# A change to a kernel

A Trainium2 kernel in raw Bass. Each change is traced through the code before it is run; then its result is given, and at the end why.

## The inputs

The reference program's inputs, by name, type and shape:

~~~text
x: float32 [64, 128, 256]
ctx_1024: float32 [64, 128, 256]
L0_xattn_igate_w: float32 [4, 768]
L0_xattn_igate_b: float32 [4]
L0_xattn_fgate_w: float32 [4, 768]
L0_xattn_fgate_b: float32 [4]
L0_xattn_out_w: float32 [256]
L0_ffn_weight: float32 [256, 256]
L1_xattn_Wq: float32 [256, 256]
L1_xattn_Wkv: float32 [256, 512]
L1_ffn_w_gate: float32 [1024, 256]
L1_ffn_w_up: float32 [1024, 256]
L1_ffn_w_down: float32 [256, 1024]
~~~

## The kernel

This version passes the check below. Parts that the changes do not touch are left out, as marked.

~~~python
from contextlib import ExitStack
import concourse.bass as bass
from concourse import mybir
P = 128
B = 64
E = 256
NH = 4
DH = E // NH
EC = E // P
GB = 4
NG = B // GB
INNER = 1024
IC = INNER // P
AUG = DH + 1
VG = E + 2 * NH + NH
BANKS = 8
LN_EPS = 1e-5
NORM_EPS = 1e-8
Q_EPS = 1e-5
ROUND = 12582912.0
ALU = mybir.AluOpType
ACT = mybir.ActivationFunctionType
AX = mybir.AxisListType
F32 = mybir.dt.float32
F16 = mybir.dt.float16
BF16 = mybir.dt.bfloat16
STAGES = ("GA", "T1", "F0", "QK", "MB", "DX", "T2", "SC", "TQ", "U", "WT", "O", "TT", "VG")
NEW, MID, OLD = {"TQ", "TT", "VG"}, {"GA", "MB", "QK", "DX", "U"}, {"T1", "F0", "T2", "SC", "WT", "O"}
USES = {"TT": 2, "GA": 1, "MB": 1}
def uses(groups):
    return [(s, i) for s in STAGES if any(s in g for g in groups) for i in range(USES.get(s, GB))]
FIRST, SECOND, BODY, NEXT, LAST = (uses(g) for g in ((NEW,), (NEW, MID), (NEW, MID, OLD), (MID, OLD), (OLD,)))
ROUNDS = len(BODY) // BANKS
assert len(BODY) % BANKS == 0
class Banks:
    def __init__(self, order, start, before):
        count = [sum(1 for i in range(start) if i % BANKS == k) for k in range(BANKS)]
        self.at = {}
        for i, use in enumerate(order):
            k = (start + i) % BANKS
            count[k] += 1
            self.at[use] = (k, count[k] + before)
    def __call__(self, stage, i=0):
        return self.at[(stage, i)]
def build(nc, x, ctx_in, ig_w, ig_b, fg_w, fg_b, out_w, w0, wq, wkv, w_gate, w_up, w_down, out):
    with ExitStack() as ctx:
        def sb(name, shape, dt=F32):
            return ctx.enter_context(nc.sbuf_tensor(name, shape, dt))
        def sem(name):
            return ctx.enter_context(nc.semaphore(name))
        ps = [ctx.enter_context(nc.psum_tensor(f"bank{k}", [P, 512], F32)) for k in range(BANKS)]
# ... lines 52 to 54 left out
        before = sb("before", [P, P])
# ... lines 56 to 58 left out
        unpick = sb("unpick", [96, 16, P], BF16)
        below = sb("below", [P, 2])
        magic = sb("magic", [P, 1])
        WX = sb("WX", [P, EC, VG])
        WGQ = sb("WGQ", [P, EC, 2 * NH])
        gate_bias = sb("gate_bias", [P, 2 * NH])
        GT = sb("GT", [P, EC, E])
        W0T = sb("W0T", [P, EC, E])
        WGU = sb("WGU", [P, EC, 2, INNER], BF16)
        WD = sb("WD", [P, IC, E], BF16)
        head_scale = sb("head_scale", [P, E])
# ... lines 70 to 80 left out
        xg = sb("xg", [P, 2, GB, E])
        cg = sb("cg", [P, 2, GB, E])
        qn = sb("qn", [P, GB, E])
# ... lines 84 to 87 left out
        spl = [sb(f"spl{p}", [96, 2, P], BF16) for p in range(2)]
# ... lines 89 to 96 left out
        am = sb("am", [96, 2, P])
        ncs = sb("ncs", [96, P])
        r1 = sb("r1", [96, 2, P])
        r2 = sb("r2", [96, 2, P])
        hi_b = sb("hi_b", [96, 2, P], BF16)
        mid_b = sb("mid_b", [96, 2, P], BF16)
        mT = sb("mT", [16, P])
        D = sb("D", [P, GB, NH, P])
        C = sb("C", [P, GB, NH, P])
        us = sb("us", [P, GB, NH, AUG])
# ... lines 107 to 112 left out
        hr = sb("hr", [P, 16])
        hh = sb("hh", [P, GB, E])
        x1 = sb("x1", [P, GB, E])
        x2 = sb("x2", [P, GB, E])
        x3 = sb("x3", [P, GB, E])
        nrm = sb("nrm", [P, GB, E])
        x1T = sb("x1T", [P, GB, E])
        x2T = sb("x2T", [P, GB, E])
        negmax = sb("negmax", [P, GB])
        esum = sb("esum", [P, GB])
        einv = sb("einv", [P, GB])
        ew = sb("ew", [P, GB, P])
        ewT = sb("ewT", [P, GB, P])
        st = [sb(f"st{i}", [P, GB, 6]) for i in range(3)]
        mv = [sb(f"mv{i}", [P, GB, 2]) for i in range(3)]
        ve = [sb(f"ve{i}", [P, GB]) for i in range(3)]
        rs = [sb(f"rs{i}", [P, GB]) for i in range(3)]
        full = [sem(f"full{k}") for k in range(BANKS)]
        clear = [sem(f"clear{k}") for k in range(BANKS)]
# ... lines 132 to 139 left out
        x_in = [sem(f"x_in{p}") for p in range(2)]
# ... lines 141 to 144 left out
        veps = [sem(f"veps{i}") for i in range(3)]
        rstd = [sem(f"rstd{i}") for i in range(3)]
        qn_ready = sem("qn_ready")
        nrm_ready = [sem(f"nrm_ready{i}") for i in range(2)]
        d_exp = sem("d_exp")
        d_cut = sem("d_cut")
        u_copied = sem("u_copied")
# ... lines 152 to 154 left out
        h_out = sem("h_out")
        h_scaled = sem("h_scaled")
        hchain = sem("hchain")
        x1_ready = sem("x1_ready")
# ... lines 159 to 161 left out
        gstep = sem("gstep")
        g_exp = sem("g_exp")
        g_log = sem("g_log")
        g_ready = sem("g_ready")
        am_copied = sem("am_copied")
        am_ready = sem("am_ready")
        sstep = sem("sstep")
        spl_ready = sem("spl_ready")
# ... lines 170 to 174 left out
        FB = 4
# ... lines 176 to 223 left out
        def hold(name, eng, semaphore, value):
            eng.wait_ge(semaphore, value)
            eng.sem_inc(held[name], 1)
        block = ctx.enter_context(nc.Block())
        def grp(t, g):
            return t[bass.ds(g * GB, GB), :, :].rearrange("b s e -> s b e")
        def schedule(eng, turn):
            turn(Banks(FIRST, 0, 0), 0, None, None, 0)
            turn(Banks(SECOND, len(FIRST), 0), 1, 0, None, 1)
            start = len(FIRST) + len(SECOND)
            with eng.Fori(0, NG // 2 - 1) as j:
                for p in range(2):
                    z = 2 * j + p
                    turn(Banks(BODY, start, z * ROUNDS), z + 2, z + 1, z, p)
            turn(Banks(NEXT, start, (NG - 2) * ROUNDS), None, NG - 1, NG - 2, 0)
            turn(Banks(LAST, start + len(NEXT), (NG - 2) * ROUNDS), None, None, NG - 1, 1)
        def feed_forward(eng, turn):
            turn(0, 0, True, False)
            with eng.Fori(0, NG // 4 - 1) as j:
                for p in range(4):
                    turn(4 * j + p + 1, (p + 1) % 4, False, False)
            for g in range(NG - 3, NG):
                turn(g, g % 4, False, g == NG - 1)
        @block.sync
        def _(sp):
# ... lines 249 to 256 left out
            sp.dma_start(raw[:, 4:6, :], w0.rearrange("(c p) n -> p c n", p=P)).then_inc(wload[2], 16)
            sp.dma_start(xg[:, 0, :, :], grp(x, 0)).then_inc(x_in[0], 16)
            sp.dma_start(cg[:, 0, :, :], grp(ctx_in, 0)).then_inc(c_in[0], 16)
            sp.wait_ge(wpe, 4)
# ... lines 261 to 267 left out
            def store(g):
                sp.wait_ge(x3_ready, GB * g + GB)
                sp.dma_start(grp(out, g), x3[:, :, :]).then_inc(x_out, 16)
            def load(g, p):
                sp.wait_ge(vaug_ready, GB * (g - 1))
                sp.dma_start(cg[:, p, :, :], grp(ctx_in, g)).then_inc(c_in[p], 16)
            def load_x(g, p):
                sp.wait_ge(x1_ready, GB * (g - 1))
                sp.dma_start(xg[:, p, :, :], grp(x, g)).then_inc(x_in[p], 16)
            sp.dma_start(xg[:, 1, :, :], grp(x, 1)).then_inc(x_in[1], 16)
            sp.dma_start(cg[:, 1, :, :], grp(ctx_in, 1)).then_inc(c_in[1], 16)
            load(2, 0)
# ... lines 280 to 294 left out
            def turn(g, p, first, last):
                if not first and not (isinstance(g, int) and g + 3 >= NG):
                    q = (p + 3) % 4
                    sp.dma_start(fx[q], grp(out, g + 3)).then_inc(f_in[q], 16)
                sp.wait_ge(fclear[7], FB * g + FB + 1)
                sp.dma_start(grp(out, g), fo[p % 2][:, :, :]).then_inc(f_out[p % 2], 16)
# ... lines 301 to 304 left out
        def _(pe):
# ... lines 306 to 347 left out
            def turn(bank, n, m, z, p):
                q = 1 - p
                def open_(stage, i=0):
                    k, value = bank(stage, i)
                    pe.wait_ge(clear[k], value)
                    return ps[k]
                def shut(mm, stage, i=0):
                    mm.then_inc(full[bank(stage, i)[0]], 1)
                def moved(stage, i=0):
                    k, value = bank(stage, i)
                    pe.wait_ge(clear[k], value + 1)
                for stage in STAGES:
                    if (stage, 0) not in bank.at:
                        continue
                    if stage == "QK":
                        pe.wait_ge(g_log, m + 1)
                        for pair in range(GB // 2):
                            o = [open_("QK", 2 * pair + odd) for odd in range(2)]
                            for i in range(GB):
# ... lines 367 to 373 left out
                    if stage == "DX":
                        pe.wait_ge(spl_ready, m + 1)
                        for b in range(GB):
                            o = open_("DX", b)
# ... lines 378 to 384 left out
                    if stage == "TQ":
                        for b in range(GB):
                            o = open_("TQ", b)
                            pe.wait_ge(qn_ready, GB * n + b + 1)
                            if b == 0:
                                pe.wait_ge(c_in[p], 8 * (n - p) + 16)
# ... lines 391 to 394 left out
                                                  cg[:, p, b, c * P:(c + 1) * P], ident[:, :])
                            shut(mm, "TQ", b)
                    if stage == "TT":
                        moved("TQ", GB - 1)
                        for r in range(EC):
                            o = open_("TT", r)
                            for c in range(EC):
# ... lines 402 to 405 left out
                    if stage == "VG":
                        for b in range(GB):
                            o = open_("VG", b)
                            for c in range(EC):
                                pe.matmul(o[:, 0:VG], qcT[p][:, EC + c, b, :], WX[:, c, :],
                                          start=(c == 0), stop=False, skip_group_check=True)
                            for c in range(EC):
# ... lines 413 to 478 left out
            def quant_t(i, s, p):
                pe.wait_ge(f_q, i + 1)
                pe.wait_ge(fclear[bTq], i + 1)
                for c in range(EC):
                    mm = pe.transpose(psh[bTq][:, c * P:(c + 1) * P], fq[:, p, s % FB, c * P:(c + 1) * P], ident_h[:, :])
                mm.then_inc(ffull[bTq], 1)
            def gate_up(i, s):
                pe.wait_ge(fclear[bTq], i + 2)
                for half in range(2):
                    for which, k in ((0, bG[half]), (1, bU[half])):
                        pe.wait_ge(fclear[k], i + 1)
                        for c in range(EC):
                            mm = pe.matmul(ps[k][:, :], fqT[:, s % 2, c, :],
                                           WGU[:, c, which, half * 512:(half + 1) * 512],
                                           start=(c == 0), stop=(c == EC - 1))
                        mm.then_inc(ffull[k], 1)
            def product_rows(i, s):
                pe.wait_ge(f_hq, i + 1)
                for half in range(2):
                    k = bH[half]
                    pe.wait_ge(fclear[k], i + 1)
                    for c in range(4):
                        cc = 4 * half + c
                        mm = pe.transpose(psh[k][:, c * P:(c + 1) * P], fhq[:, s % 2, cc * P:(cc + 1) * P], ident_h[:, :])
                    mm.then_inc(ffull[k], 1)
            def down(i, s):
                pe.wait_ge(fclear[bO], i + 1)
                for cc in range(IC):
                    if cc % 4 == 0:
                        pe.wait_ge(fclear[bH[cc // 4]], i + 2)
                    mm = pe.matmul(ps[bO][:, 0:E], fhT[:, s % 2, cc * P:(cc + 1) * P], WD[:, cc, :],
                                   start=(cc == 0), stop=(cc == IC - 1))
                mm.then_inc(ffull[bO], 1)
            quant_t(0, 0, 0)
            def ffn_turn(g, p, first, last):
                for s in range(FB):
                    i = FB * g + s
                    gate_up(i, s)
                    if s < FB - 1:
                        quant_t(i + 1, s + 1, p % 2)
                    elif not last:
                        quant_t(i + 1, 0, 1 - p % 2)
                    if s > 1 or not first:
                        product_rows(i - 2, s + 2)
                    if s > 2 or not first:
                        down(i - 3, s + 1)
# ... lines 525 to 531 left out
        def _(act):
# ... lines 533 to 558 left out
            def turn(bank, n, m, z, p):
                q = 1 - p
                def filled(stage, i=0):
                    k, value = bank(stage, i)
                    act.wait_ge(full[k], value)
                    return ps[k], clear[k]
                for stage in STAGES:
                    if (stage, 0) not in bank.at:
                        continue
                    if stage == "GA":
                        o, done = filled("GA")
                        act.activation(ncs[:, :], o[0:96, P:2 * P], ACT.Copy)
                        act.activation(am[:, 0, :], o[0:96, 0:P], ACT.Copy).then_inc(done, 1)
                    if stage in ("T1", "T2"):
                        for b in range(GB):
                            o, done = filled(stage, b)
                            act.activation((x1T if stage == "T1" else x2T)[:, b, :], o[:, 0:E], ACT.Copy).then_inc(done, 1)
                    if stage == "MB":
                        o, done = filled("MB")
                        act.activation(thr[q][:, :], o[:, 0:16], ACT.Exp).then_inc(done, 1)
                    if stage == "DX":
                        for b in range(GB):
                            o, done = filled("DX", b)
                            act.activation(D[:, b, :, :], o[:, :].rearrange("p (h s) -> p h s", h=NH),
                                           ACT.Exp).then_inc(done, 1)
                    if stage == "SC":
                        for b in range(GB):
                            o, done = filled("SC", b)
                            act.wait_ge(maxed, GB * z + b + 1)
                            act.activation(ew[:, b, :], o[:, 0:P], ACT.Exp, bias=negmax[:, b:b + 1],
                                           accum_out=esum[:, b:b + 1]).then_inc(done, 1)
                    if stage == "TQ":
                        for b in range(GB):
                            o, done = filled("TQ", b)
                            act.activation(qcT[p][:, :, b, :], o[:, :].rearrange("p (c s) -> p c s", c=4),
                                           ACT.Copy).then_inc(done, 1)
                    if stage == "U":
                        for b in range(GB):
                            o, done = filled("U", b)
                            v = o[:, 0:NH * AUG].rearrange("p (h d) -> p h d", h=NH)
                            act.activation(us[:, b, :, :], v, ACT.Copy)
                            act.activation(usq[:, b, :, :], v[:, :, 0:DH], ACT.Square).then_inc(done, 1)
                    if stage == "WT":
                        for b in range(GB):
                            o, done = filled("WT", b)
                            act.activation(ewT[:, b, :], o[:, 0:P], ACT.Copy).then_inc(done, 1)
                    if stage == "TT":
                        for r in range(EC):
                            o, done = filled("TT", r)
                            act.activation(keyT[p][:, r, :], o[:, :], ACT.Copy).then_inc(done, 1)
                    if stage == "VG":
                        for b in range(GB):
                            o, done = filled("VG", b)
                            act.activation(vg[p][:, b, :], o[:, 0:VG], ACT.Copy).then_inc(done, 1)
                        act.wait_ge(gstep, 4 * n + 3)
                        act.activation(gexp[:, :, :], gabs[:, :, :], ACT.Exp, scale=-1.0).then_inc(g_exp, 1)
                        act.wait_ge(g_exp, n + 1)
                        act.activation(glog[:, :, :], gexp[:, :, :], ACT.Ln, bias=1.0).then_inc(g_log, 1)
            schedule(act, turn)
            act.sem_inc(phase1, 1)
            act.wait_ge(phase1, 2)
            def filled2(k, i):
                act.wait_ge(ffull[k], i + 1)
            def quantised_t(i, s):
                filled2(0, i)
                act.activation(fqT[:, s % 2, :, :], ps[0][:, :].bitcast(BF16)[:, 0:E].rearrange("p (c t) -> p c t", c=EC),
                               ACT.Copy).then_inc(fclear[0], 1)
            def silu(i, s, p):
                for half in range(2):
                    k = 1 + 2 * half
                    filled2(k, i)
                    act.activation(fsil[:, s % 2, half, :], ps[k][:, :], ACT.Silu,
                                   scale=fback[:, p, s % FB, 0:1]).then_inc(fclear[k], 1)
            def scale_product(i, s):
                act.wait_ge(f_hs, i + 1)
                act.activation(fhr[:, s % 2, :], fh[:, s % 2, :], ACT.Identity, scale=hscale[:, s % FB:s % FB + 1],
                               bias=magic[:, 0:1]).then_inc(f_hr, 1)
            def product_t(i, s):
                for half in range(2):
                    k = 5 + half
                    filled2(k, i)
                    act.activation(fhT[:, s % 2, half * 512:(half + 1) * 512], ps[k][:, :].bitcast(BF16)[:, 0:512],
                                   ACT.Copy).then_inc(fclear[k], 1)
            def scale_rows(g):
                act.wait_ge(f_sc, 3 * g + 3)
                for b in range(FB):
                    act.activation(fr[:, b, :], fn[:, b, :], ACT.Identity, scale=fs127[:, b:b + 1],
                                   bias=magic[:, 0:1]).then_inc(f_r, 1)
            scale_rows(0)
            quantised_t(0, 0)
            def ffn_turn(g, p, first, last):
                for s in range(FB):
                    i = FB * g + s
                    silu(i, s, p % 2)
                    if s or not first:
                        scale_product(i - 1, s + 3)
                    if s < FB - 1 or not last:
                        quantised_t(i + 1, s + 1)
                    if s > 1 or not first:
                        product_t(i - 2, s + 2)
                    if s == 2 and not last:
                        scale_rows(g + 1)
# ... lines 661 to 665 left out
        def _(pool):
# ... lines 667 to 670 left out
            pool.memset(before[:, :], 1.0)
            pool.memset(minus_half[:, :], -0.5)
            pool.memset(magic[:, :], ROUND)
            pool.memset(ones[:, :], 1.0)
            pool.memset(pick[:, :, :], 0.0)
            pool.memset(unpick[:, :, :], 0.0)
            pool.memset(nlf[:, :, :], 0.0)
# ... lines 678 to 684 left out
            pool.memset(below[0:32, 0:1], 0.0)
            pool.memset(below[0:64, 1:2], 0.0).then_inc(sel0, 1)
            pool.wait_ge(sel0, 2)
            for c in range(EC):
# ... lines 689 to 699 left out
            pool.affine_select(out=before[:, :], in_=before[:, :], compare_op=ALU.is_gt, fill=0.0,
                               base=0, pattern=[[1, P]], channel_multiplier=-1).then_inc(consts, 1)
            for m, v in ((pick, 1.0), (unpick, -1.0)):
                for k in range(3):
                    pool.affine_select(out=m[:, :, :], in_=m[:, :, :], compare_op=ALU.not_equal, fill=v,
                                       base=-32 * k, pattern=[[-1, 16], [0, P]],
                                       channel_multiplier=1).then_inc(sel0, 1)
                    n += 1
                    pool.wait_ge(sel0, n)
            pool.sem_inc(ready, 1)
            def power(i, group):
                pool.wait_ge(veps[i], group + 1)
                pool.tensor_tensor(rs[i][:, :], ve[i][:, :], minus_half[:, 0:GB], ALU.pow).then_inc(rstd[i], 1)
            def turn(bank, n, m, z, p):
                q = 1 - p
                if m is not None:
                    hold("pool", pool, am_ready, m + 1)
                    pool.tensor_copy(hi_b[:, :, :], am[:, :, :]).then_inc(sstep, 1)
                    source, part, rest = am, hi_b, r1
                    for k in range(2):
                        hold("pool", pool, sstep, 6 * m + 3 * k + 1)
                        pool.tensor_scalar(rest[:, :, :], part[:, :, :], below[0:96, k:k + 1], None,
                                           ALU.mult).then_inc(sstep, 1)
                        pool.wait_ge(sstep, 6 * m + 3 * k + 2)
                        pool.tensor_tensor(rest[:, :, :], rest[:, :, :], source[:, :, :], ALU.add).then_inc(sstep, 1)
                        hold("pool", pool, sstep, 6 * m + 3 * k + 3)
                        if k == 0:
                            pool.tensor_copy(mid_b[:, :, :], r1[:, :, :]).then_inc(sstep, 1)
                            source, part, rest = r1, mid_b, r2
                    pool.tensor_copy(spl[q][:, :, :], r2[:, :, :]).then_inc(spl_ready, 1)
                if z is not None:
                    power(2, z)
                if n is not None:
                    power(0, n)
                if m is not None:
                    for b in range(GB):
                        k, value = bank("DX", b)
                        hold("pool", pool, clear[k], value + 1)
                        pool.affine_select(out=D[:, b, :, :], in_=D[:, b, :, :], compare_op=ALU.is_ge, fill=0.0,
                                           base=0, pattern=[[0, NH], [1, P]],
                                           channel_multiplier=-1).then_inc(d_cut, 1)
                    pool.wait_ge(h_var, m + 1)
                    pool.tensor_tensor(hr[:, :], hv[:, :], minus_half[:, :], ALU.pow).then_inc(h_rstd, 1)
                    for b in range(GB):
                        pool.wait_ge(h_out, m + 1)
                        pool.tensor_tensor(hh[:, b, :], hh[:, b, :], head_scale[:, :], ALU.mult).then_inc(h_scaled, 1)
                    power(1, m)
                if n is not None:
                    for b in range(GB):
                        k, value = bank("VG", b)
                        pool.wait_ge(clear[k], value + 1)
                        mean = vg[p][:, b, E + 2 * NH:VG].unsqueeze(2).broadcast_to([P, NH, DH])
                        pool.tensor_tensor(vaug[p][:, b, :, 0:DH], cg[:, p, b, :].rearrange("p (h d) -> p h d", h=NH),
                                           mean, ALU.subtract).then_inc(vaug_ready, 1)
            schedule(pool, turn)
            def ffn_pow(g):
                pool.wait_ge(f_ve, g + 1)
                pool.tensor_tensor(frs[:, :], fve[:, :], minus_half[:, 0:FB], ALU.pow).then_inc(f_rs, 1)
            def ffn_round(i, s):
                pool.wait_ge(f_hr, i + 1)
                pool.tensor_tensor(fhq[:, s % 2, :], fhr[:, s % 2, :], magic[:, 0:1].broadcast_to([P, INNER]),
                                   ALU.subtract).then_inc(f_hq, 1)
            def ffn_round_x(g, p):
                for b in range(FB):
                    pool.wait_ge(f_r, FB * g + b + 1)
                    pool.tensor_tensor(fq[:, p, b, :], fr[:, b, :], magic[:, 0:1].broadcast_to([P, E]),
                                       ALU.subtract).then_inc(f_q, 1)
            ffn_pow(0)
            ffn_round_x(0, 0)
            def ffn_turn(g, p, first, last):
                for s in range(FB):
                    if s == 3 and not last:
                        ffn_round_x(g + 1, 1 - p % 2)
                    if s or not first:
                        ffn_round(FB * g + s - 1, s + 3)
                    if s == 0 and not last:
                        ffn_pow(g + 1)
# ... lines 777 to 779 left out
        def _(dve):
# ... lines 781 to 783 left out
            def link(ins):
                chain[0] += 1
                ins.then_inc(hstep, 1)
                dve.wait_ge(hstep, chain[0])
# ... lines 788 to 813 left out
            def statistics(i, src, group):
                for b in range(GB):
                    dve.bn_stats(st[i][:, b, :], src[:, b, :]).then_inc(stats[i], 1)
                hold("dve", dve, stats[i], GB * group + GB)
                for b in range(GB):
                    dve.bn_aggr(mv[i][:, b, :], st[i][:, b, :]).then_inc(aggr[i], 1)
                dve.wait_ge(aggr[i], GB * group + GB)
                dve.tensor_scalar(ve[i][:, :], mv[i][:, :, 1], LN_EPS, 64.0 if i == 0 else 1.0,
                                  ALU.add, ALU.mult).then_inc(veps[i], 1)
            def normalise(i, dst, src, group, done):
                dve.wait_ge(rstd[i], group + 1)
                for b in range(GB):
                    dve.tensor_scalar(dst[:, b, :], src[:, b, :], mv[i][:, b, 0:1], rs[i][:, b:b + 1],
                                      ALU.subtract, ALU.mult).then_inc(done, 1)
            def turn(bank, n, m, z, p):
                q = 1 - p
                def filled(stage, i=0):
                    k, value = bank(stage, i)
                    dve.wait_ge(full[k], value)
                    return ps[k], clear[k]
                def moved(stage, i):
                    k, value = bank(stage, i)
                    dve.wait_ge(clear[k], value + 1)
                if m is not None:
                    moved("GA", 0)
                    dve.tensor_tensor_scan(out=am[:, 1, :], data0=am[:, 0, :], data1=am[:, 0, :], initial=-3.0e38,
                                           op0=ALU.max, op1=ALU.max).then_inc(am_ready, 1)
                    dve.wait_ge(am_ready, m + 1)
                    dve.tensor_tensor(mT[:, :], ncs[0:16, :], am[0:16, 1, :], ALU.subtract).then_inc(m_ready, 1)
                if n is not None:
                    dve.wait_ge(x_in[p], 8 * (n - p) + 16)
                    statistics(0, xg[:, p, :, :], n)
                if z is not None:
                    for b in range(GB):
                        o, done = filled("F0", b)
                        dve.scalar_tensor_tensor(out=x2[:, b, :], in0=o[:, 0:E], scalar=mean_abs[:, 0:1],
                                                 in1=x1[:, b, :], op0=ALU.mult, op1=ALU.add).then_inc(done, 1)
                    moved("F0", GB - 1)
                    statistics(2, x2, z)
                    normalise(2, nrm, x2, z, nrm_ready[1])
                if n is not None:
                    normalise(0, qn, xg[:, p, :, :], n, qn_ready)
                if m is not None:
                    for i in range(GB):
                        pair, odd = i // 2, i % 2
                        if odd == 0:
                            dve.wait_ge(d_cut, GB * m + 2 * pair + 2)
                        o, done = filled("QK", i)
                        view = [t[:, 2 * pair:2 * pair + 2, odd::2, :] for t in (C, D)]
                        dve.tensor_tensor(view[0], o[:, :].rearrange("p (b h s) -> p b h s", b=2, h=2),
                                          view[1], ALU.mult).then_inc(done, 1)
                if z is not None:
                    for b in range(GB):
                        k, value = bank("SC", b)
                        dve.wait_ge(full[k], value)
                        dve.tensor_reduce(negmax[:, b:b + 1], ps[k][:, 0:P], AX.X, ALU.max,
                                          negate=True).then_inc(maxed, 1)
                    moved("SC", GB - 1)
                    dve.reciprocal(einv[:, :], esum[:, :]).then_inc(inved, 1)
                if m is not None:
                    for b in range(GB):
                        moved("U", b)
                        dve.tensor_reduce(hvar[:, 4 * b:4 * b + 4], usq[:, b, :, :], AX.X, ALU.add).then_inc(u_copied, 1)
                    sums = us[:, :, :, DH:AUG].rearrange("p b h o -> p (b h o)")
                    dve.scalar_tensor_tensor(out=hn[:, :], in0=sums, scalar=-1.0, in1=sums,
                                             op0=ALU.mult, op1=ALU.max).then_inc(hchain, 1)
                    dve.wait_ge(hchain, 5 * m + 1)
                    dve.tensor_tensor(he[:, :], hn[:, :], thr[q][:, :], ALU.max).then_inc(hchain, 1)
                    dve.wait_ge(hchain, 5 * m + 2)
                    dve.tensor_scalar(hn[:, :], he[:, :], NORM_EPS, 1e18, ALU.add, ALU.min).then_inc(hchain, 1)
                    dve.wait_ge(hchain, 5 * m + 3)
                    dve.scalar_tensor_tensor(out=he[:, :], in0=hn[:, :], scalar=LN_EPS * DH, in1=hn[:, :],
                                             op0=ALU.mult, op1=ALU.mult).then_inc(hchain, 1)
                    dve.wait_ge(hchain, 5 * m + 4)
                    dve.wait_ge(u_copied, GB * m + GB)
                    dve.tensor_tensor(hsum[:, :], hvar[:, :], he[:, :], ALU.add).then_inc(hchain, 1)
                    dve.wait_ge(hchain, 5 * m + 5)
                    dve.tensor_scalar(hv[:, :], hsum[:, :], 1.0 / DH, None, ALU.mult).then_inc(h_var, 1)
                if z is not None:
                    dve.wait_ge(inved, z + 1)
                    if not isinstance(z, int) or z > 0:
                        dve.wait_ge(x_out, 16 * z)
                    for b in range(GB):
                        o, done = filled("O", b)
                        dve.scalar_tensor_tensor(out=x3[:, b, :], in0=o[:, 0:E], scalar=einv[:, b:b + 1],
                                                 in1=x2[:, b, :], op0=ALU.mult, op1=ALU.add).then_inc(done, 1)
                    moved("O", GB - 1)
                    dve.sem_inc(x3_ready, GB)
                if m is not None:
                    dve.wait_ge(h_rstd, m + 1)
                    for b in range(GB):
                        i = dve.tensor_tensor(hh[:, b, :].rearrange("p (h d) -> p h d", h=NH), us[:, b, :, 0:DH],
                                              hr[:, 4 * b:4 * b + 4].unsqueeze(2).broadcast_to([P, NH, DH]), ALU.mult)
                    i.then_inc(h_out, 1)
                    for b in range(GB):
                        dve.wait_ge(h_scaled, GB * m + b + 1)
                        dve.tensor_tensor(x1[:, b, :], xg[:, q, b, :], hh[:, b, :], ALU.add).then_inc(x1_ready, 1)
                    dve.wait_ge(x1_ready, GB * m + GB)
                    statistics(1, x1, m)
                    normalise(1, nrm, x1, m, nrm_ready[0])
                if n is not None:
                    moved("VG", GB - 1)
                    dve.tensor_tensor(gates[:, :, :], vg[p][:, :, E:E + 2 * NH],
                                      gate_bias[:, :].unsqueeze(1).broadcast_to([P, GB, 2 * NH]),
                                      ALU.add).then_inc(gstep, 1)
                    dve.wait_ge(gstep, 4 * n + 1)
                    dve.tensor_scalar(gneg[:, :, :], gates[:, :, NH:], -1.0, None, ALU.mult).then_inc(gstep, 1)
                    dve.wait_ge(gstep, 4 * n + 2)
                    dve.tensor_tensor(gabs[:, :, :], gates[:, :, NH:], gneg[:, :, :], ALU.max).then_inc(gstep, 1)
                    rep = [P, 3, GB, NH]
                    dve.tensor_copy(igr[:, :, 0:16].rearrange("p k (b h) -> p k b h", b=GB),
                                    gates[:, :, 0:NH].unsqueeze(1).broadcast_to(rep)).then_inc(g_ready, 1)
                    dve.tensor_scalar(gneg[:, :, :], gneg[:, :, :], 0.0, None, ALU.max).then_inc(gstep, 1)
                    dve.wait_ge(gstep, 4 * n + 4)
                    dve.wait_ge(g_log, n + 1)
                    dve.tensor_tensor(nlf[:, :, 0:16].rearrange("p k (b h) -> p k b h", b=GB),
                                      gneg[:, :, :].unsqueeze(1).broadcast_to(rep),
                                      glog[:, :, :].unsqueeze(1).broadcast_to(rep), ALU.add).then_inc(g_ready, 1)
            schedule(dve, turn)
            dve.sem_inc(phase1, 1)
            def ffn_norm(g, p, step):
                if step == 0:
# ... lines 936 to 941 left out
                    dve.wait_ge(f_mv, GB * g + GB)
                    dve.tensor_scalar(fve[:, :], fmv[:, :, 1], LN_EPS, None, ALU.add).then_inc(f_ve, 1)
                if step == 1:
                    dve.wait_ge(f_rs, g + 1)
# ... lines 946 to 963 left out
            def ffn_mul(i, s, p):
                for half in range(2):
                    k = 2 + 2 * half
                    dve.wait_ge(ffull[k], i + 1)
                    dve.wait_ge(fclear[k - 1], i + 2)
                    ins = dve.scalar_tensor_tensor(out=fh[:, s % 2, half * 512:(half + 1) * 512], in0=ps[k][:, :],
                                             scalar=fback[:, p, s % FB, 1:2], in1=fsil[:, s % 2, half, :],
                                             op0=ALU.mult, op1=ALU.mult)
                    ins.then_inc(fclear[k], 1)
                dve.wait_ge(fclear[4], i + 2)
                dve.tensor_reduce(hmax[:, s % FB:s % FB + 1], fh[:, s % 2, :], AX.X, ALU.max,
                                  apply_absolute_value=True).then_inc(f_hm, 1)
            def row_scale(i, s):
                dve.wait_ge(f_hm, i + 1)
                dve.tensor_scalar(hback[:, s % FB:s % FB + 1], hmax[:, s % FB:s % FB + 1], Q_EPS, None,
                                  ALU.max).then_inc(fsc2, 1)
            def row_inverse(i, s):
                dve.wait_ge(fsc2, 3 * i + 1)
                dve.reciprocal(hinv[:, s % FB:s % FB + 1], hback[:, s % FB:s % FB + 1]).then_inc(fsc2, 1)
                dve.tensor_scalar(hmax[:, s % FB:s % FB + 1], hback[:, s % FB:s % FB + 1], down_scale[:, 0:1], None,
                                  ALU.mult).then_inc(fsc2, 1)
                dve.wait_ge(fsc2, 3 * i + 2)
                dve.tensor_scalar(hscale[:, s % FB:s % FB + 1], hinv[:, s % FB:s % FB + 1], 127.0, None,
                                  ALU.mult).then_inc(f_hs, 1)
            def ffn_out(i, s, g, p):
                if s % FB == 0 and (not isinstance(g, int) or g > 1):
                    dve.wait_ge(f_out[p % 2], 8 * (g - p % 2))
                dve.wait_ge(ffull[7], i + 1)
                dve.wait_ge(fsc2, 3 * i + 3)
                dve.scalar_tensor_tensor(out=fo[p % 2][:, s % FB, :], in0=ps[7][:, 0:E],
                                         scalar=hmax[:, s % FB:s % FB + 1], in1=fx[p][:, s % FB, :],
                                         op0=ALU.mult, op1=ALU.add).then_inc(fclear[7], 1)
# ... lines 996 to 1015 left out
_INS = ['x', 'ctx_1024', 'L0_xattn_igate_w', 'L0_xattn_igate_b', 'L0_xattn_fgate_w', 'L0_xattn_fgate_b',
        'L0_xattn_out_w', 'L0_ffn_weight', 'L1_xattn_Wq', 'L1_xattn_Wkv', 'L1_ffn_w_gate', 'L1_ffn_w_up',
        'L1_ffn_w_down']
_OUTS = [((64, 128, 256), 'float32')]
def kernel(**inputs):
# ... lines 1021 to 1026 left out
    for name in _INS:
        a = _np.ascontiguousarray(inputs[name])
        arrays[f"in_{name}_dram"] = a
        args.append(nc.dram_tensor(f"in_{name}_dram", a.shape, _mybir.dt.from_np(a.dtype), kind="ExternalInput").ap())
    for i, (shape, dtype) in enumerate(_OUTS):
        dt = _mybir.dt.from_np(_np.dtype(dtype))
        args.append(nc.dram_tensor(f"out_{i}_dram", shape, dt, kind="ExternalOutput").ap())
# ... lines 1034 to 1037 left out
~~~

## The check

Each version is built for the chip and then run in the instruction-level simulator with its race detector on. The run must end, and the outputs must be finite and agree with the reference within bounds. A version can fail by a data race, a semaphore race, a deadlock, NaN or inf, wrong values, a read of memory that it has not written, or a refusal by the build. The simulator fills memory that was never written with NaN and refuses most reads of bytes that still belong to an earlier tile.

## Change 1, to the kernel above

~~~diff
--- before.py
+++ after.py
@@ -24,8 +24,8 @@
 F32 = mybir.dt.float32
 F16 = mybir.dt.float16
 BF16 = mybir.dt.bfloat16
-STAGES = ("GA", "T1", "F0", "QK", "MB", "DX", "T2", "SC", "TQ", "U", "WT", "O", "TT", "VG")
-NEW, MID, OLD = {"TQ", "TT", "VG"}, {"GA", "MB", "QK", "DX", "U"}, {"T1", "F0", "T2", "SC", "WT", "O"}
+STAGES = ("GA", "T1", "F0", "MB", "DX", "QK", "T2", "SC", "U", "WT", "O", "TQ", "VG", "TT")
+NEW, MID, OLD = {"TQ", "TT", "VG"}, {"GA", "MB", "DX", "QK", "U"}, {"T1", "F0", "T2", "SC", "WT", "O"}
 USES = {"TT": 2, "GA": 1, "MB": 1}
 def uses(groups):
     return [(s, i) for s in STAGES if any(s in g for g in groups) for i in range(USES.get(s, GB))]
@@ -59,6 +59,7 @@
         unpick = sb("unpick", [96, 16, P], BF16)
         below = sb("below", [P, 2])
         magic = sb("magic", [P, 1])
+        zero = sb("zero", [P, 4])
         WX = sb("WX", [P, EC, VG])
         WGQ = sb("WGQ", [P, EC, 2 * NH])
         gate_bias = sb("gate_bias", [P, 2 * NH])
@@ -97,7 +98,6 @@
         am = sb("am", [96, 2, P])
         ncs = sb("ncs", [96, P])
         r1 = sb("r1", [96, 2, P])
-        r2 = sb("r2", [96, 2, P])
         hi_b = sb("hi_b", [96, 2, P], BF16)
         mid_b = sb("mid_b", [96, 2, P], BF16)
         mT = sb("mT", [16, P])
@@ -118,6 +118,7 @@
         nrm = sb("nrm", [P, GB, E])
         x1T = sb("x1T", [P, GB, E])
         x2T = sb("x2T", [P, GB, E])
+        shift = sb("shift", [P, GB])
         negmax = sb("negmax", [P, GB])
         esum = sb("esum", [P, GB])
         einv = sb("einv", [P, GB])
@@ -145,6 +146,8 @@
         veps = [sem(f"veps{i}") for i in range(3)]
         rstd = [sem(f"rstd{i}") for i in range(3)]
         qn_ready = sem("qn_ready")
+        shift_ready = sem("shift_ready")
+        mean_rstd = sem("mean_rstd")
         nrm_ready = [sem(f"nrm_ready{i}") for i in range(2)]
         d_exp = sem("d_exp")
         d_cut = sem("d_cut")
@@ -162,6 +165,7 @@
         gstep = sem("gstep")
         g_exp = sem("g_exp")
         g_log = sem("g_log")
+        key_ready = sem("key_ready")
         g_ready = sem("g_ready")
         am_copied = sem("am_copied")
         am_ready = sem("am_ready")
@@ -272,7 +276,7 @@
                 sp.wait_ge(vaug_ready, GB * (g - 1))
                 sp.dma_start(cg[:, p, :, :], grp(ctx_in, g)).then_inc(c_in[p], 16)
             def load_x(g, p):
-                sp.wait_ge(x1_ready, GB * (g - 1))
+                sp.wait_ge(x1_ready, g - 1)
                 sp.dma_start(xg[:, p, :, :], grp(x, g)).then_inc(x_in[p], 16)
             sp.dma_start(xg[:, 1, :, :], grp(x, 1)).then_inc(x_in[1], 16)
             sp.dma_start(cg[:, 1, :, :], grp(ctx_in, 1)).then_inc(c_in[1], 16)
@@ -360,7 +364,7 @@
                     if (stage, 0) not in bank.at:
                         continue
                     if stage == "QK":
-                        pe.wait_ge(g_log, m + 1)
+                        pe.wait_ge(key_ready, m + 1)
                         for pair in range(GB // 2):
                             o = [open_("QK", 2 * pair + odd) for odd in range(2)]
                             for i in range(GB):
@@ -395,7 +399,6 @@
                                                   cg[:, p, b, c * P:(c + 1) * P], ident[:, :])
                             shut(mm, "TQ", b)
                     if stage == "TT":
-                        moved("TQ", GB - 1)
                         for r in range(EC):
                             o = open_("TT", r)
                             for c in range(EC):
@@ -406,6 +409,7 @@
                     if stage == "VG":
                         for b in range(GB):
                             o = open_("VG", b)
+                            moved("TQ", b)
                             for c in range(EC):
                                 pe.matmul(o[:, 0:VG], qcT[p][:, EC + c, b, :], WX[:, c, :],
                                           start=(c == 0), stop=False, skip_group_check=True)
@@ -588,6 +592,10 @@
                             act.activation(ew[:, b, :], o[:, 0:P], ACT.Exp, bias=negmax[:, b:b + 1],
                                            accum_out=esum[:, b:b + 1]).then_inc(done, 1)
                     if stage == "TQ":
+                        act.wait_ge(shift_ready, n + 1)
+                        for b in range(GB):
+                            act.activation(qn[:, b, :], xg[:, p, b, :], ACT.Identity, scale=rs[0][:, b:b + 1],
+                                           bias=shift[:, b:b + 1]).then_inc(qn_ready, 1)
                         for b in range(GB):
                             o, done = filled("TQ", b)
                             act.activation(qcT[p][:, :, b, :], o[:, :].rearrange("p (c s) -> p c s", c=4),
@@ -606,6 +614,9 @@
                         for r in range(EC):
                             o, done = filled("TT", r)
                             act.activation(keyT[p][:, r, :], o[:, :], ACT.Copy).then_inc(done, 1)
+                        k, value = bank("TT", EC - 1)
+                        act.wait_ge(clear[k], value + 1)
+                        act.sem_inc(key_ready, 1)
                     if stage == "VG":
                         for b in range(GB):
                             o, done = filled("VG", b)
@@ -671,6 +682,7 @@
             pool.memset(before[:, :], 1.0)
             pool.memset(minus_half[:, :], -0.5)
             pool.memset(magic[:, :], ROUND)
+            pool.memset(zero[:, :], 0.0)
             pool.memset(ones[:, :], 1.0)
             pool.memset(pick[:, :, :], 0.0)
             pool.memset(unpick[:, :, :], 0.0)
@@ -710,39 +722,32 @@
             def power(i, group):
                 pool.wait_ge(veps[i], group + 1)
                 pool.tensor_tensor(rs[i][:, :], ve[i][:, :], minus_half[:, 0:GB], ALU.pow).then_inc(rstd[i], 1)
+            def cut(bank, m):
+                for b in range(GB):
+                    k, value = bank("DX", b)
+                    hold("pool", pool, clear[k], value + 1)
+                    pool.affine_select(out=D[:, b, :, :], in_=D[:, b, :, :], compare_op=ALU.is_ge, fill=0.0,
+                                       base=0, pattern=[[0, NH], [1, P]], channel_multiplier=-1).then_inc(d_cut, 1)
             def turn(bank, n, m, z, p):
-                q = 1 - p
                 if m is not None:
-                    hold("pool", pool, am_ready, m + 1)
-                    pool.tensor_copy(hi_b[:, :, :], am[:, :, :]).then_inc(sstep, 1)
-                    source, part, rest = am, hi_b, r1
-                    for k in range(2):
-                        hold("pool", pool, sstep, 6 * m + 3 * k + 1)
-                        pool.tensor_scalar(rest[:, :, :], part[:, :, :], below[0:96, k:k + 1], None,
-                                           ALU.mult).then_inc(sstep, 1)
-                        pool.wait_ge(sstep, 6 * m + 3 * k + 2)
-                        pool.tensor_tensor(rest[:, :, :], rest[:, :, :], source[:, :, :], ALU.add).then_inc(sstep, 1)
-                        hold("pool", pool, sstep, 6 * m + 3 * k + 3)
-                        if k == 0:
-                            pool.tensor_copy(mid_b[:, :, :], r1[:, :, :]).then_inc(sstep, 1)
-                            source, part, rest = r1, mid_b, r2
-                    pool.tensor_copy(spl[q][:, :, :], r2[:, :, :]).then_inc(spl_ready, 1)
+                    cut(bank, m)
                 if z is not None:
                     power(2, z)
                 if n is not None:
                     power(0, n)
+                    pool.wait_ge(rstd[0], n + 1)
+                    pool.tensor_tensor(shift[:, :], mv[0][:, :, 0], rs[0][:, :], ALU.mult).then_inc(mean_rstd, 1)
+                    pool.wait_ge(mean_rstd, n + 1)
+                    pool.tensor_tensor(shift[:, :], zero[:, 0:GB], shift[:, :], ALU.subtract).then_inc(shift_ready, 1)
                 if m is not None:
                     for b in range(GB):
-                        k, value = bank("DX", b)
-                        hold("pool", pool, clear[k], value + 1)
-                        pool.affine_select(out=D[:, b, :, :], in_=D[:, b, :, :], compare_op=ALU.is_ge, fill=0.0,
-                                           base=0, pattern=[[0, NH], [1, P]],
-                                           channel_multiplier=-1).then_inc(d_cut, 1)
+                        k, value = bank("U", b)
+                        pool.wait_ge(clear[k], value + 1)
+                        pool.tensor_tensor(hh[:, b, :].rearrange("p (h d) -> p h d", h=NH), us[:, b, :, 0:DH],
+                                           head_scale[:, :].rearrange("p (h d) -> p h d", h=NH),
+                                           ALU.mult).then_inc(h_scaled, 1)
                     pool.wait_ge(h_var, m + 1)
                     pool.tensor_tensor(hr[:, :], hv[:, :], minus_half[:, :], ALU.pow).then_inc(h_rstd, 1)
-                    for b in range(GB):
-                        pool.wait_ge(h_out, m + 1)
-                        pool.tensor_tensor(hh[:, b, :], hh[:, b, :], head_scale[:, :], ALU.mult).then_inc(h_scaled, 1)
                     power(1, m)
                 if n is not None:
                     for b in range(GB):
@@ -834,15 +839,28 @@
                 def moved(stage, i):
                     k, value = bank(stage, i)
                     dve.wait_ge(clear[k], value + 1)
+                def cut_product(pair):
+                    dve.wait_ge(d_cut, GB * m + 2 * pair + 2)
+                    for odd in range(2):
+                        o, done = filled("QK", 2 * pair + odd)
+                        view = [t[:, 2 * pair:2 * pair + 2, odd::2, :] for t in (C, D)]
+                        dve.tensor_tensor(view[0], o[:, :].rearrange("p (b h s) -> p b h s", b=2, h=2),
+                                          view[1], ALU.mult).then_inc(done, 1)
                 if m is not None:
                     moved("GA", 0)
                     dve.tensor_tensor_scan(out=am[:, 1, :], data0=am[:, 0, :], data1=am[:, 0, :], initial=-3.0e38,
                                            op0=ALU.max, op1=ALU.max).then_inc(am_ready, 1)
                     dve.wait_ge(am_ready, m + 1)
+                    dve.tensor_copy(hi_b[:, :, :], am[:, :, :]).then_inc(sstep, 1)
+                    dve.wait_ge(sstep, 3 * m + 1)
+                    dve.scalar_tensor_tensor(out=r1[:, :, :], in0=hi_b[:, :, :], scalar=below[0:96, 0:1],
+                                             in1=am[:, :, :], op0=ALU.mult, op1=ALU.add).then_inc(sstep, 1)
+                    dve.wait_ge(sstep, 3 * m + 2)
+                    dve.tensor_copy(mid_b[:, :, :], r1[:, :, :]).then_inc(sstep, 1)
+                    dve.wait_ge(sstep, 3 * m + 3)
+                    dve.scalar_tensor_tensor(out=spl[q][:, :, :], in0=mid_b[:, :, :], scalar=below[0:96, 1:2],
+                                             in1=r1[:, :, :], op0=ALU.mult, op1=ALU.add).then_inc(spl_ready, 1)
                     dve.tensor_tensor(mT[:, :], ncs[0:16, :], am[0:16, 1, :], ALU.subtract).then_inc(m_ready, 1)
-                if n is not None:
-                    dve.wait_ge(x_in[p], 8 * (n - p) + 16)
-                    statistics(0, xg[:, p, :, :], n)
                 if z is not None:
                     for b in range(GB):
                         o, done = filled("F0", b)
@@ -850,18 +868,12 @@
                                                  in1=x1[:, b, :], op0=ALU.mult, op1=ALU.add).then_inc(done, 1)
                     moved("F0", GB - 1)
                     statistics(2, x2, z)
+                if m is not None:
+                    cut_product(0)
+                if z is not None:
                     normalise(2, nrm, x2, z, nrm_ready[1])
-                if n is not None:
-                    normalise(0, qn, xg[:, p, :, :], n, qn_ready)
                 if m is not None:
-                    for i in range(GB):
-                        pair, odd = i // 2, i % 2
-                        if odd == 0:
-                            dve.wait_ge(d_cut, GB * m + 2 * pair + 2)
-                        o, done = filled("QK", i)
-                        view = [t[:, 2 * pair:2 * pair + 2, odd::2, :] for t in (C, D)]
-                        dve.tensor_tensor(view[0], o[:, :].rearrange("p (b h s) -> p b h s", b=2, h=2),
-                                          view[1], ALU.mult).then_inc(done, 1)
+                    cut_product(1)
                 if z is not None:
                     for b in range(GB):
                         k, value = bank("SC", b)
@@ -870,6 +882,9 @@
                                           negate=True).then_inc(maxed, 1)
                     moved("SC", GB - 1)
                     dve.reciprocal(einv[:, :], esum[:, :]).then_inc(inved, 1)
+                if n is not None:
+                    dve.wait_ge(x_in[p], 8 * (n - p) + 16)
+                    statistics(0, xg[:, p, :, :], n)
                 if m is not None:
                     for b in range(GB):
                         moved("U", b)
@@ -901,16 +916,15 @@
                     dve.sem_inc(x3_ready, GB)
                 if m is not None:
                     dve.wait_ge(h_rstd, m + 1)
-                    for b in range(GB):
-                        i = dve.tensor_tensor(hh[:, b, :].rearrange("p (h d) -> p h d", h=NH), us[:, b, :, 0:DH],
-                                              hr[:, 4 * b:4 * b + 4].unsqueeze(2).broadcast_to([P, NH, DH]), ALU.mult)
-                    i.then_inc(h_out, 1)
-                    for b in range(GB):
-                        dve.wait_ge(h_scaled, GB * m + b + 1)
-                        dve.tensor_tensor(x1[:, b, :], xg[:, q, b, :], hh[:, b, :], ALU.add).then_inc(x1_ready, 1)
-                    dve.wait_ge(x1_ready, GB * m + GB)
+                    dve.wait_ge(h_scaled, GB * m + GB)
+                    heads = hh[:, :, :].rearrange("p b (h d) -> p (b h) d", h=NH)
+                    dve.tensor_tensor(heads, heads, hr[:, :].unsqueeze(2).broadcast_to([P, GB * NH, DH]),
+                                      ALU.mult).then_inc(h_out, 1)
+                    dve.wait_ge(h_out, m + 1)
+                    dve.tensor_tensor(x1[:, :, :], xg[:, q, :, :], hh[:, :, :], ALU.add).then_inc(x1_ready, 1)
+                    dve.wait_ge(x1_ready, m + 1)
                     statistics(1, x1, m)
-                    normalise(1, nrm, x1, m, nrm_ready[0])
+                rep = [P, 3, GB, NH]
                 if n is not None:
                     moved("VG", GB - 1)
                     dve.tensor_tensor(gates[:, :, :], vg[p][:, :, E:E + 2 * NH],
@@ -920,10 +934,12 @@
                     dve.tensor_scalar(gneg[:, :, :], gates[:, :, NH:], -1.0, None, ALU.mult).then_inc(gstep, 1)
                     dve.wait_ge(gstep, 4 * n + 2)
                     dve.tensor_tensor(gabs[:, :, :], gates[:, :, NH:], gneg[:, :, :], ALU.max).then_inc(gstep, 1)
-                    rep = [P, 3, GB, NH]
                     dve.tensor_copy(igr[:, :, 0:16].rearrange("p k (b h) -> p k b h", b=GB),
                                     gates[:, :, 0:NH].unsqueeze(1).broadcast_to(rep)).then_inc(g_ready, 1)
                     dve.tensor_scalar(gneg[:, :, :], gneg[:, :, :], 0.0, None, ALU.max).then_inc(gstep, 1)
+                if m is not None:
+                    normalise(1, nrm, x1, m, nrm_ready[0])
+                if n is not None:
                     dve.wait_ge(gstep, 4 * n + 4)
                     dve.wait_ge(g_log, n + 1)
                     dve.tensor_tensor(nlf[:, :, 0:16].rearrange("p k (b h) -> p k b h", b=GB),
~~~

### Trace

1. Hunks in order.
- `STAGES` and `MID`: MB and DX move before QK, and TQ, VG, TT become the tail. Bank indices and `full`/`clear` values follow.
- New `zero` [P,4] and `shift` [P,4]; `r2` removed; new semaphores `shift_ready`, `mean_rstd`, `key_ready`.
- Sync: `load_x` waits `x1_ready >= g - 1`.
- PE: QK waits `key_ready`; TT loses `moved("TQ", GB - 1)`; VG gains `moved("TQ", b)`.
- ACT: writes `qn` from `xg`, `rs[0]`, `shift`; publishes `key_ready` after TT.
- Pool: memset of `zero`; split arithmetic removed; `cut` comes first; `shift` and `hh` products added.
- DVE: makes `hi_b`, `r1`, `mid_b`, `spl`; QK products split in pairs; `statistics(0)` moves after SC; head scaling and `x1` become whole-tile operations; `normalise(1)` moves after the gates.

2. Bank counts. FIRST is 10 uses: TQ 0-3, VG 4-7, TT 0,1. SECOND is 24: GA 2, MB 3, DX 4-7, QK 0-3, U 4-7, TQ 0-3, VG 4-7, TT 0,1. BODY is 1+4+4+1+4+4+4+4+4+4+4+4+4+2 = 48, so `ROUNDS` is 6. It starts at 34, bank 2: GA 2, T1 3-6, F0 7,0,1,2, MB 3, DX 4-7, QK 0-3, T2 4-7, SC 0-3, U 4-7, WT 0-3, O 4-7, TQ 0-3, VG 4-7, TT 0,1. The next GA is bank 2 again. NEXT is 38 uses and LAST starts after them at the printed `start + len(NEXT)`. Every engine uses the same `Banks`, so the values agree.

3. Can PE block on a bank whose consumer is behind it? QK pair 0 opens banks 0,1, last used by F0, which DVE clears before `cut_product(0)`. Pair 1 opens 2 (F0) and 3 (MB, cleared by ACT). T2 opens 4-7 after ACT clears DX. SC opens 0-3 after `cut_product(1)`. VG opens 4-7 after DVE clears O. TT opens 0,1 after ACT clears TQ. No opener needs a later PE stage.

4. Is there a cycle through the new `qn` path? ACT at TQ waits `shift_ready >= n + 1`. Pool produces it after `cut`, `power(2,z)` and `power(0,n)`. The last needs `veps[0]`, made by DVE after `moved("SC", GB - 1)`; ACT does SC before TQ. `cut` needs DX from ACT, also earlier, and `power(2,z)` needs F0 statistics that DVE issues before waiting for any cut. DVE's later U wait is met by ACT U, which precedes TQ. In turn 0 this path is `statistics(0)`, `power`, `shift`, `qn`, TQ, VG. This path advances.

5. End of a middle turn. ACT VG waits for PE VG, then for `gstep >= 4n+3`. DVE reaches the gates after O, `h_rstd`, `h_scaled`, `x1` and `statistics(1)`. Pool gives `h_scaled` after U and `h_rstd` after `h_var`; it goes to `power(1,m)` before VG. DVE's `normalise(1)` gets `rstd[1]` from that. DVE then waits `g_log`, which ACT makes after `gabs` is published by the third `gstep` increment; the fourth increment is also before the normalisation. ACT next drains TT. The chain has an end.

6. New `qn` bytes. ACT reads `xg[:, p]`: DVE waits `x_in[p]`, then `veps[0]`, then Pool's `shift_ready`, so the DMA is ordered before ACT. `rs[0]` precedes `shift`, with `pool.wait_ge(rstd[0], n + 1)` between. `mv[0]` is published through `aggr` and `veps`. The in-place subtraction follows the `mean_rstd` wait. `zero` is memset before the setup waits. Result: x*rs - mean*rs, the same affine as before, with the factor 64 still in `ve[0]`.

7. Are these overwritten too early? Pool writes the next `shift` and `rs[0]` only after having waited for VG clears of the previous `n`, which ACT posts after its `qn` instructions. DVE rewrites `mv[0]` after `moved("VG", GB - 1)`, behind Pool's read. ACT rewrites `qn` after having consumed all TQ results of the earlier turn. `load_x(g)` waits for `x1` of group g-2: count g-1, one increment per group now. For g=2 it waits 1, for g=3 it waits 2. The ACT read of that group happened one turn earlier. Other `x1_ready` waits could stand in left-out lines; none printed remains on the old unit.

8. Split arithmetic on DVE. For m=0 the `sstep` values are 1, 2, 3; for m=1 they are 4, 5, 6, matching `3 * m + 1` to `3 * m + 3`. Each dependent read has a wait: `am_ready` before `hi_b`, then `sstep` before `r1`, `mid_b` and `spl`. This matters, since the Trainium skill's VectorE page says the DRAIN does not make a same-engine read-after-write safe. Formulas match the old multiply then add, and the factor from `below` makes the product exact if it is 0 or -1; the -1 fill is not printed but unchanged.

9. Who orders `below` for DVE, formerly a Pool-only reader? Pool's final `below` memset increments `sel0`, Pool waits `sel0 >= 2`, and later does `power(0,0)` and `shift`. DVE first reads `below` in turn 1, after turn 0's `moved("VG", GB - 1)`, which depends on ACT's wait for that Pool result. So setup is ordered. `spl[q]` alternates, and PE reads it behind `spl_ready >= m + 1`.

10. `key_ready`. ACT waits the last TT clear and only then increments, so `keyT` is written; r=0 precedes r=1 on ACT's strict FIFO. For m=0 PE needs 1, given in turn 0. The old `g_log` wait also covered `qcT`; PE now waits every `moved("TQ", b)` in VG before TT, and QK comes later still. TT losing its own wait closes on the same four waits. The QK operands are partly left out.

11. `D` and `C`. Pool cuts `D` after the DX clear; DVE waits `d_cut` 4m+2 for pair 0 and 4m+4 for pair 1. The next ACT DX comes after U, whose PE work follows QK clears by DVE, so the old `D` is spent.

12. `hh`. Pool writes it after U clears; ACT's `us` copy precedes the `usq` increment. Pool's overwrite in the next turn is behind this turn's `power(1,m)`, which waits on `statistics(1)`, after DVE read `hh`. DVE waits `h_scaled >= 4m+4`, multiplies in place, waits `h_out >= m+1`, then adds. The `heads` view merges b and h with strides 256 and 64, a uniform step; `hr` index 4b+h agrees. Only factor order changes. ACT's next `us` write is behind DVE's QK clears of the next turn, which follow its `h_scaled` wait.

13. `nrm` is shared. `normalise(2)` follows F0, so PE's T1 has read the old contents. `normalise(1)` follows SC's `full`, so T2 has read its own. `x1` is rewritten after F0 used it, and read by the moved normalisation after `x1_ready`.

14. Legality. Pool touches only SBUF. ACT Identity takes [P,1] scale and bias as in `scale_rows`. DVE's new operands are SBUF starting at partition 0, with fp32 scalars and bf16 streams. Space falls by about 1 KiB; three semaphores are added, and the full semaphore total is not printed.

15. Weighing. No printed access is left without an order and no wait lacks its increments. The riskiest new access is ACT reading `xg`, `rs[0]` and `shift`; `act.wait_ge(shift_ready, n + 1)` closes its inputs and the VG clear waits close its reuse. Left-out consumers of changed semaphores are the remaining doubt. The forecast is a pass.

Verdict before the run: it passes the check (chance of passing: 85 in 100).

### Result

The version passed the check.

## Why change 1 passed

A near version failed with a data race:

~~~text
RaceCondition: Single-core race (core 0)
READ(qcT0) without proper synchronization with prior op WRITE(qcT0) which is Activation instruction #28, but this READ is only synchronized with Activation instructions through #27.
Prior Instruction I-2705 : ACT Activation wait:S[full0]>=1 out=[dt.float32@qcT0_set:[[2048, 128], [512, 4], [1, 128]]] in=[dt.float32@bank0_set:[[512, 128], [1, 512]], 0, 1, 0] func=ActivationFunctionType.Copy  update:S[clear0]++1
[cut]
~~~

From that version to this one:

~~~diff
--- before.py
+++ after.py
@@ -400,5 +400,4 @@
                             shut(mm, "TQ", b)
                     if stage == "TT":
-                        moved("TQ", GB - 1)
                         for r in range(EC):
                             o = open_("TT", r)
@@ -411,4 +410,5 @@
                         for b in range(GB):
                             o = open_("VG", b)
+                            moved("TQ", b)
                             for c in range(EC):
                                 pe.matmul(o[:, 0:VG], qcT[p][:, EC + c, b, :], WX[:, c, :],
~~~

The easiest place to break is `qcT` between TQ and VG. ACT copies each TQ bank into `qcT[p]`, and PE's VG matmul takes `qcT[p][:, EC + c, b, :]`. With VG now ahead of TT, the wait inside TT no longer precedes that read. In turn 0 VG opens banks 4-7 and TQ uses 0-3, so `open_("VG", b)` says nothing about the copies. PE's TQ wait on `qn_ready` covers ACT's earlier `qn` instructions, not the copies.

`moved("TQ", b)` in VG closes it: for b = 0 it needs `clear[0]` at 2, one beyond the value the TQ opener needed, and the copy supplies that increment. The four waits also precede TT, so TT may drop its own.

The near version kept `moved("TQ", GB - 1)` in TT and had none in VG. Its message names the write: the copy to `qcT0` from `bank0`, waiting `full0` >= 1 and incrementing `clear0`, which is TQ 0 of turn 0. The unnamed reader is likely the first VG matmul; it was ordered only through ACT #27, likely the last `qn` activation, with the copy at #28. The rule, from the code and the message: a reader on another engine must be ordered after its producer, for instance by a wait, direct or through other engines' waits, on the increment carried by that producer or by a later compute instruction of that engine, as one `moved("TQ", GB - 1)` did for all four copies in the kernel above.

On a chip. No chip run of this version is shown, and a pass in the simulator leaves that open.

The trace in hindsight. The forecast was right. Step 10 decided it: "PE now waits every `moved("TQ", b)` in VG before TT". It used those waits to cover TT and QK, without spelling out that VG itself, now first, has no other order against the copies; step 15 ranked the `shift` inputs as riskier instead. Recounting gives 48 BODY uses and 24 in SECOND. Step 8's -1 for `below` was a guess, since the printed memsets write only its zeros; steps 10 and 7 rested partly on left-out QK, TT and `x1_ready` consumer lines. The pass settles, for the checker, step 15's doubt about left-out consumers and step 14's about the semaphore total.

To carry over. When stages on one engine are reordered, check whether a wait in the stage that used to come first also protected the other stage, and whether the new first reader waits, directly or through other engines' waits, on the increment carried by its own producer or by a later compute instruction of that engine.
